# A change to a kernel

A Trainium2 kernel in Tile for eight cores. Each change is traced through the code before it is run; then its result is given, and at the end why.

## The inputs

From the reference program:

~~~python
kernel_name = 'mk_xattn_ffn_d1_seqx_r8_a23d23'
~~~

The reference program's inputs, by name, type and shape, before any split over the cores:

~~~text
x: bfloat16 [32, 64, 128]
ctx_1024: bfloat16 [32, 64, 128]
fside_BxSx3_0: bfloat16 [32, 64, 3]
L0_xattn_Wq: bfloat16 [128, 128]
L0_xattn_bq: bfloat16 [128]
L0_xattn_Wk: bfloat16 [128, 128]
L0_xattn_bk: bfloat16 [128]
L0_xattn_Wv: bfloat16 [128, 128]
L0_xattn_bv: bfloat16 [128]
L0_xattn_Wo: bfloat16 [128, 128]
L0_xattn_bo: bfloat16 [128]
L0_xattn_dist_emb: bfloat16 [33, 16]
L0_ffn_gate_wi: bfloat16 [128, 512]
L0_ffn_gate_bi: bfloat16 [512]
L0_ffn_gate_wo: bfloat16 [512, 128]
L0_ffn_gate_bo: bfloat16 [128]
L0_ffn_exp_wi: bfloat16 [8, 128, 512]
L0_ffn_exp_bi: bfloat16 [8, 512]
L0_ffn_exp_wo: bfloat16 [8, 512, 128]
L0_ffn_exp_bo: bfloat16 [8, 128]
~~~

## The kernel

This version passes the check below.

~~~python
import math
import ml_dtypes
import numpy as np
from concourse import bass, mybir
BF = mybir.dt.bfloat16
F16 = mybir.dt.float16
F32 = mybir.dt.float32
I32 = mybir.dt.int32
ACTF = mybir.ActivationFunctionType
ALU = mybir.AluOpType
AX = mybir.AxisListType
ET = mybir.EngineType
SELU_L = 1.0507009873554805
SELU_A = 1.6732632423543772
NB = 4
L = 64
D = 128
H = 16
HD = 8
E = 8
F = 512
FC = 4
NTOK = NB * L
C = 32
ISQ = 1.0 / math.sqrt(HD)
def input_shard_spec():
    ax = ("core_a", "core_b", "hbm")
    return {
        "x": (ax, None, None),
        "ctx_1024": (ax, None, None),
        "fside_BxSx3_0": (ax, None, None),
    }
def _consts():
    p = np.arange(128)
    thr = ((p % 32) + 1.0) ** 2 * (25.0 / 1024.0)
    h8 = (p[:, None] // HD) % 8 == np.arange(8)[None, :]
    mks = p[:, None] // 32 == np.arange(4)[None, :]
    iota = np.broadcast_to(np.arange(1, C + 1) - 512.0, (128, C))
    return np.concatenate(
        [thr[:, None], -(thr * (1 - 2.0 ** -21))[:, None], mks, h8, iota], axis=1
    ).astype(np.float32)
def bc(ap, axis, n):
    v = ap.unsqueeze(axis)
    shape = list(v.shape)
    shape[axis] = n
    return v.to_broadcast(shape)
def kernel(tc, ins, outs):
    nc = tc.nc
    out = outs[0]
    x, ctx, fs = ins["x"], ins["ctx_1024"], ins["fside_BxSx3_0"]
    de = ins["L0_xattn_dist_emb"]
    colf_d = nc.inline_tensor(_consts(), name="c_colf")
    DVE, ACT, PE, POOL = nc.vector, nc.scalar, nc.tensor, nc.gpsimd
    with (
        tc.sbuf_pool(name="c", bufs=1) as cp,
        tc.sbuf_pool(name="w", bufs=3) as wp,
        tc.psum_pool(name="ps", bufs=4) as pp,
        tc.manual_schedule(),
    ):
        def ct_(shape, dt, name):
            return cp.tile(shape, dt, name=name)
        def bank(name, pool=pp, tag="s"):
            return pool.tile([128, 512], F32, name=name, tag=tag)
        pq = ct_([128, 2, L, 3], BF, "pq")
        pk = ct_([128, 2, 3], BF, "pk")
        xt = ct_([128, 2, D], BF, "xt")
        xp = ct_([128, 2, D], BF, "xp")
        ct = ct_([128, 2, D], BF, "ct")
        colf = ct_([128, 14 + C], F32, "colf")
        Wq, Wk, Wv, Wo = [ct_([D, D], BF, n) for n in ("Wq", "Wk", "Wv", "Wo")]
        emb = ct_([128, 2 * H], BF, "emb")
        bz = ct_([128, 9, D], BF, "bz")
        brow = bz[:, 0:4, :]
        gbo, gbi, ebi, ebo, e0 = [bz[:, 4 + i, :] for i in range(5)]
        gwi = ct_([D, F], BF, "gwi")
        gwo = ct_([D, FC, D], BF, "gwo")
        ewi = ct_([D, E, F], BF, "ewi")
        ewo = ct_([D, E, FC, D], BF, "ewo")
        z = ct_([128, 512], BF, "z")
        DVE.memset(z[:], 0.0)
        DVE.memset(bz[:].rearrange("p a b -> p (a b)"), 0.0)
        DVE.memset(e0[0:1], 1.0)
        e0c = bc(e0, 1, 2)
        def pairv(ap):
            return ap[:, :, :].rearrange("b s d -> (b s) d").rearrange("(a p) d -> p a d", p=128)
        fsf = fs[:, :, :].rearrange("b k c -> (b k c)")
        sld, gld = nc.sync.dma_start, nc.gpsimd.dma_start
        n3 = L * 3
        fsb = fsf.rearrange("(a b f) -> b a f", b=2, f=n3)
        pqv = [pq[64 * hb:64 * hb + 64].rearrange("p a k c -> p a (k c)") for hb in range(2)]
        sld(out=pk[:], in_=fsf.rearrange("(a p c) -> p a c", p=128, c=3))
        sld(out=pqv[0], in_=bc(fsb[0], 0, 64))
        sld(out=xt[:], in_=pairv(x))
        sld(out=ct[:], in_=pairv(ctx))
        sld(out=Wk[:], in_=ins["L0_xattn_Wk"][:, :])
        sld(out=Wv[:], in_=ins["L0_xattn_Wv"][:, :])
        sld(out=colf[:], in_=colf_d[:, :])
        sld(out=Wq[:], in_=ins["L0_xattn_Wq"][:, :])
        sld(out=brow[0:1, 2, :], in_=ins["L0_xattn_bv"][:].unsqueeze(0))
        sld(out=brow[0:1, 0, :], in_=ins["L0_xattn_bq"][:].unsqueeze(0))
        sld(out=Wo[:], in_=ins["L0_xattn_Wo"][:, :])
        sld(out=gwi[:], in_=ins["L0_ffn_gate_wi"][:, :])
        sld(out=gwo[:], in_=ins["L0_ffn_gate_wo"][:, :].rearrange("(c p) h -> p c h", c=FC))
        sld(out=brow[0:1, 3, :], in_=ins["L0_xattn_bo"][:].unsqueeze(0))
        sld(out=gbi[0:FC], in_=ins["L0_ffn_gate_bi"][:].rearrange("(c p) -> c p", c=FC))
        sld(out=gbo[0:1], in_=ins["L0_ffn_gate_bo"][:].unsqueeze(0))
        sld(out=ebi[0:E * FC], in_=ins["L0_ffn_exp_bi"][:, :].rearrange("e (c p) -> (e c) p", c=FC))
        sld(out=ebo[0:E], in_=ins["L0_ffn_exp_bo"][:, :])
        sld(out=xp[:].rearrange("p a d -> p (a d)"), in_=x[:, :, :].rearrange("b s d -> (b s d)").rearrange("(p f) -> p f", p=128))
        for g in range(2):
            e2 = slice(4 * g, 4 * g + 4)
            sld(out=ewi[:, e2, :], in_=ins["L0_ffn_exp_wi"][e2, :, :].rearrange("e h f -> h e f"))
            sld(out=ewo[:, e2], in_=ins["L0_ffn_exp_wo"][e2, :, :].rearrange("e (c p) h -> p e c h", c=FC))
        lna = ct_([128, 1], F32, "lna")
        DVE.memset(lna[:], math.log(SELU_A))
        dummy = ct_([1, 1], F32, "dummy")
        ACT.activation(out=dummy[:], in_=lna[0:1, :], func=ACTF.Exp)
        mhalf = ct_([128, 2], F32, "mhalf")
        DVE.memset(mhalf[:], -0.5)
        vm = ct_([128, NB, 8, 18], F16, "vm")
        QB = ct_([128, 2, 2, 128], F16, "QB")
        DVE.memset(vm[:].rearrange("p a b c -> p (a b c)"), 0.0)
        DVE.memset(QB[:].rearrange("p a b c -> p (a b c)"), 0.0)
        for c in range(2):
            DVE.memset(vm[64 * c:64 * c + 64, :, :, 16 + c], 1.0)
        def heat(tile, n, w=512):
            for _ in range(n):
                PE.matmul(tile[:, 0:w], lhsT=z[:, 0:128], rhs=z[:, 0:w], start=True, stop=True, skip_group_check=True)
        one = ct_([128, 128], BF, "one")
        gld(out=pqv[1], in_=bc(fsb[1], 0, 64))
        POOL.memset(one[:], 1.0)
        id2 = ct_([128, 64], F16, "id2")
        POOL.affine_select(out=id2[:], in_=one[:, 0:64], pattern=[[-1, 64]], compare_op=ALU.is_equal, fill=0.0, base=0, channel_multiplier=1)
        POOL.affine_select(out=id2[:], in_=id2[:], pattern=[[-1, 64]], compare_op=ALU.not_equal, fill=1.0, base=-64, channel_multiplier=1)
        sel_w = ct_([128, L, 32], F16, "sel_w")
        ACT.copy(out=sel_w[:, 32:64], in_=bc(id2[:, 32:64], 2, 32))
        DVE.tensor_copy(out=sel_w[:, 0:32], in_=bc(id2[:, 0:32], 2, 32))
        ident = ct_([128, 128], BF, "ident")
        POOL.affine_select(out=ident[:], in_=one[:], pattern=[[-1, 128]], compare_op=ALU.is_equal, fill=0.0, base=0, channel_multiplier=1)
        gld(out=brow[0:1, 1, :], in_=ins["L0_xattn_bk"][:].unsqueeze(0))
        gld(out=emb[:], in_=bass.AP(de[:, :].tensor, 0, [[0, 4], [H, 32], [1, 2 * H]]))
        id16 = ct_([128, 128], F16, "id16")
        POOL.tensor_copy(out=id16[:], in_=ident[:])
        def mm(o, lhsT, rhs, start=False, stop=True):
            PE.matmul(o, lhsT=lhsT, rhs=rhs, start=start, stop=stop, skip_group_check=True)
        warm = bank("warm")
        heat(warm, 8)
        dif = ct_([128, 2, 3, L], F32, "dif")
        DVE.tensor_tensor(out=dif[:].rearrange("p a c k -> p a k c"), in0=pq[:], in1=bc(pk[:], 2, L), op=ALU.subtract)
        sq = ct_([128, 2, 3, L], F32, "sq")
        ACT.activation(out=sq[:], in_=dif[:], func=ACTF.Square)
        mv1 = ct_([128, 2, 2], F32, "mv1")
        rs1 = ct_([128, 2], F32, "rs1")
        st = [wp.tile([128, 6], F32, name="st") for _ in range(2)]
        for i in range(2):
            DVE.bn_stats(out=st[i][:], in_=xt[:, i, :])
        for i in range(2):
            DVE.bn_aggr(out=mv1[:, i, :], in_=st[i][:])
        s2 = ct_([128, 2, L], F32, "s2")
        DVE.tensor_tensor(out=s2[:], in0=sq[:, :, 0, :], in1=sq[:, :, 1, :], op=ALU.add)
        ve1 = ct_([128, 2], F32, "ve1")
        DVE.tensor_scalar(out=ve1[:], in0=mv1[:, :, 1], scalar1=1e-5, scalar2=None, op0=ALU.add)
        POOL.tensor_tensor(out=rs1[:], in0=ve1[:], in1=mhalf[:], op=ALU.pow)
        DVE.tensor_tensor(out=s2[:], in0=s2[:], in1=sq[:, :, 2, :], op=ALU.add)
        tp = pp.tile([128, 2, 128], BF, name="tp", tag="s")
        for i in range(2):
            PE.transpose(tp[:, i, :], ct[:, i, :], ident[:])
        ctT = ct_([128, NTOK], BF, "ctT")
        ACT.copy(out=ctT[:], in_=tp[:].rearrange("p a b -> p (a b)"))
        psk = bank("psk")
        mm(psk[:, 0:256], brow[:, 1, :], e0c, start=True)
        mm(psk[:, 0:256], Wk[:], ctT[:])
        kTs = ct_([128, 2, 2, L], F16, "kTs")
        psv = pp.tile([128, NB, D], F32, name="psv", tag="s")
        for b in range(NB):
            for c in range(2):
                mm(psv[64 * c:64 * c + 64, b, :], ctT[:, L * b:L * b + L], Wv[:], start=(b == 0))
        mm(psv[:], e0, bc(brow[:, 2, :], 1, NB))
        hl = ct_([128, 2, 2, L], F16, "hl")
        hs = ct_([128, 2, L], F16, "hs")
        DVE.tensor_scalar(out=hs[64:128], in0=s2[64:128], scalar1=30.0, scalar2=None, op0=ALU.min)
        DVE.tensor_scalar(out=hl[0:64, :, 0, :], in0=s2[0:64], scalar1=30.0, scalar2=None, op0=ALU.min)
        ACT.copy(out=hl[0:64, :, 1, :], in_=hs[64:128])
        for hh in range(2):
            for hb in range(2):
                ACT.copy(out=kTs[64 * hb:64 * hb + 64, hh], in_=psk[64 * hh:64 * hh + 64, 0:256].rearrange("p (a b k) -> p b a k", a=2, b=2)[:, hb])
        DVE.scalar_tensor_tensor(out=hl[64:128, :, 1, :], in0=s2[64:128], scalar=30.0, in1=hs[64:128], op0=ALU.min, op1=ALU.subtract)
        DVE.scalar_tensor_tensor(out=hl[64:128, :, 0, :], in0=s2[0:64], scalar=30.0, in1=hl[0:64, :, 0, :], op0=ALU.min, op1=ALU.subtract)
        KM = ct_([128, 8, 2, 2, L], F16, "KM")
        def kmask(eng, h):
            eng.tensor_scalar(out=KM[:, h].rearrange("p a b k -> p (a b k)"), in0=kTs[:].rearrange("p a b k -> p (a b k)"), scalar1=colf[:, 6 + h:7 + h], scalar2=None, op0=ALU.mult)
        embd = ct_([128, H], F32, "embd")
        POOL.tensor_tensor(out=embd[:], in0=emb[:, H:2 * H], in1=emb[:, 0:H], op=ALU.subtract)
        ebD = ct_([128, 4, H], F16, "ebD")
        POOL.tensor_tensor(out=ebD[:], in0=bc(embd[:], 1, 4), in1=bc(colf[:, 2:6], 2, H), op=ALU.mult)
        ebA = ct_([128, 4, H], F16, "ebA")
        POOL.tensor_scalar(out=ebA[:], in0=ebD[:], scalar1=0.5, scalar2=None, op0=ALU.mult)
        xn = ct_([128, 2, D], F16, "xn")
        for i in range(2):
            DVE.tensor_scalar(out=xn[:, i, :], in0=xt[:, i, :], scalar1=mv1[:, i, 0:1], scalar2=rs1[:, i:i + 1], op0=ALU.subtract, op1=ALU.mult)
        sel_tiles = {}
        def sel(st):
            pr, jq = st // 4, st % 4
            ps = pp.tile([128, 4, 128], F32, name="selp", tag="s")
            for jj in range(4):
                j = 4 * jq + jj
                mm(ps[:, jj, :], sel_w[:, 4 * j:4 * j + 4, :].rearrange("p a b -> p (a b)"), hl[:, pr, :, :].rearrange("p a b -> p (a b)"), start=True)
            sel_tiles[st] = ps
        oh_tiles = {}
        def step(st, act):
            oh = wp.tile([128, 4, 128], BF, name="oh", bufs=5)
            ps = sel_tiles[st]
            if act:
                ACT.activation(out=oh[:], in_=ps[:], func=ACTF.Sign, bias=colf[:, 1:2])
                oh_tiles[st] = (oh, ebA)
            else:
                DVE.tensor_scalar(out=oh[:], in0=ps[:], scalar1=colf[:, 0:1], scalar2=-0.5, op0=ALU.is_ge, op1=ALU.add)
                oh_tiles[st] = (oh, ebD)
        oT = ct_([128, 2, 128], F16, "oT")
        P = [wp.tile([128, H, L], F16, name="P") for _ in range(2)]
        pT = [wp.tile([128, 8, 128], F16, name="pT") for _ in range(2)]
        with tc.psum_pool(name="pb", bufs=2) as pb:
            S = [pb.tile([128, L, H], F32, name="S", tag="S") for _ in range(2)]
            def bias(st):
                pr, jq = st // 4, st % 4
                oh, eb = oh_tiles[st]
                for jj in range(4):
                    j = 4 * jq + jj
                    mm(S[pr][:, 4 * j:4 * j + 4, :].rearrange("p k h -> p (k h)"), oh[:, jj, :], eb[:].rearrange("p a h -> p (a h)"), start=(j % 8 == 0), stop=False)
            def scores(pr):
                for kh in range(2):
                    for hh in range(2):
                        mm(S[pr][:, 32 * kh:32 * kh + 32, 8 * hh:8 * hh + 8], QB[:, hh, pr, :],
                           KM[:, :, hh, pr, 32 * kh:32 * kh + 32].rearrange("p h k -> p k h"), stop=False)
            nm = {}
            def rowmax(pr):
                t = wp.tile([128, H], BF, name="nm", bufs=2)
                DVE.tensor_reduce(out=t[:], in_=S[pr][:].rearrange("p k h -> p h k"), axis=AX.X, op=ALU.max, negate=True)
                nm[pr] = t
            def submax(pr):
                for kh in range(2):
                    mm(S[pr][:, 32 * kh:32 * kh + 32, :].rearrange("p k h -> p (k h)"), ident[:], bc(nm[pr][:], 1, 32))
            def expo(pr, q):
                hs_ = slice(8 * q, 8 * q + 8)
                ACT.activation(out=P[pr][:, hs_, :], in_=S[pr][:, :, hs_].rearrange("p k h -> p h k"), func=ACTF.Exp)
            def ptrans(pr, q, n):
                b = bank("pt")
                heat(b, n)
                pt = b[:].bitcast(F16)[:, 0:512].rearrange("p (a b) -> p a b", b=128)
                for hp in range(4):
                    h0 = 8 * q + 2 * hp
                    PE.transpose(pt[:, hp, :], P[pr][:, h0:h0 + 2, :].rearrange("p a b -> p (a b)"), id16[:])
                return pt
            def pevac(pr, q, pt, eng):
                eng(out=pT[pr][:, 4 * q:4 * q + 4, :], in_=pt)
            def pvmm(pr, q, po):
                v = po[:, 0:144].rearrange("p (a c) -> p a c", c=18)
                for hp in range(4 * q, 4 * q + 4):
                    for hb in range(2):
                        mm(v[64 * hb:64 * hb + 64, hp, :], pT[pr][:, hp, 64 * hb:64 * hb + 64], vm[:, 2 * pr + hb, hp, :], start=(hp == 0))
            sel(0)
            step(0, True)
            tp = pp.tile([128, 2, 128], F16, name="tp", tag="s")
            for i in range(2):
                PE.transpose(tp[:, i, :], xn[:, i, :], id16[:])
            xnT = ct_([128, NTOK], F16, "xnT")
            ACT.copy(out=xnT[:], in_=tp[:].rearrange("p a b -> p (a b)"))
            sel(1)
            step(1, False)
            for c in range(2):
                ACT.copy(
                    out=vm[64 * c:64 * c + 64, :, :, 8 * c:8 * c + 8],
                    in_=psv[64 * c:64 * c + 64].rearrange("p b (hp two d) -> p b hp two d", two=2, d=8)[:, :, :, c, :])
            for h in range(3):
                kmask(POOL, h)
            for h in range(3, 6):
                kmask(DVE, h)
            sel(2)
            step(2, True)
            psq = [bank("psq") for _ in range(2)]
            for t in psq:
                mm(t[:, 0:256], Wq[:], xnT[:], start=True)
                mm(t[:, 0:256], brow[:, 0, :], e0c)
            for hb in range(2):
                for hh in range(2):
                    src = psq[hb][64 * hh:64 * hh + 64, 0:256].rearrange("p (a b k) -> p b a k", a=2, b=2)[:, hb]
                    dst = QB[64 * hb:64 * hb + 64, hh, :, 64 * hb:64 * hb + 64]
                    if hb == 0:
                        ACT.activation(out=dst, in_=src, func=ACTF.Copy, scale=ISQ)
                    else:
                        DVE.tensor_scalar(out=dst, in0=src, scalar1=ISQ, scalar2=None, op0=ALU.mult)
            for h in range(6, 8):
                kmask(DVE, h)
            bias(0)
            bias(1)
            sel(3)
            step(3, False)
            sel(4)
            step(4, True)
            bias(2)
            sel(5)
            step(5, False)
            sel(6)
            step(6, True)
            scores(0)
            bias(3)
            sel(7)
            step(7, True)
            rowmax(0)
            bias(4)
            bias(5)
            bias(6)
            scores(1)
            bias(7)
            submax(0)
            rowmax(1)
            expo(0, 0)
            expo(0, 1)
            b0 = bank("pt")
            heat(b0, 1)
            submax(1)
            pt0 = ptrans(0, 0, 0)
            pevac(0, 0, pt0, DVE.tensor_copy)
            expo(1, 0)
            expo(1, 1)
            pt1 = ptrans(0, 1, 0)
            pevac(0, 1, pt1, DVE.tensor_copy)
            pt2 = ptrans(1, 0, 0)
            po0 = bank("po")
            pvmm(0, 0, po0)
            pvmm(0, 1, po0)
            pevac(1, 0, pt2, DVE.tensor_copy)
            pt3 = ptrans(1, 1, 0)
        def attn_rc(v):
            rc = wp.tile([128, 8, 2], F32, name="rc")
            DVE.reciprocal(out=rc[:], in_=v[:, :, 16:18])
            return rc
        def attn_on(v, rc):
            on = wp.tile([128, H, HD], F16, name="on")
            DVE.tensor_tensor(out=on[:].rearrange("p (a c) d -> p a c d", c=2), in0=v[:, :, 0:16].rearrange("p a (c d) -> p a c d", c=2), in1=bc(rc[:], 3, HD), op=ALU.mult)
            return on
        def attn_out(pr, on):
            pst = pp.tile([128, 128], F16, name="pst", tag="s")
            PE.transpose(pst[:], on[:].rearrange("p a b -> p (a b)"), id16[:])
            ACT.copy(out=oT[:, pr, :], in_=pst[:])
        def oproj_pre(pr, n, pool):
            pw = bank("pw", pool, "w")
            heat(pw, n)
            mm(pw[:, 0:128], e0, brow[:, 3, :], start=True)
            mm(pw[:, 0:128], ident[:], xt[:, pr, :])
            return pw
        mv2 = ct_([128, 2, 2], F32, "mv2")
        rs2 = ct_([128, 2], F32, "rs2")
        xc = ct_([128, 2, D], F16, "xc")
        yn = ct_([128, 2, D], F16, "yn")
        ynT = ct_([128, 2, 128], F16, "ynT")
        bos = ct_([128, D], BF, "bos")
        bos8 = ct_([128, D], BF, "bos8")
        wvg = gwi[:].rearrange("p (c f) -> p f c", c=FC)
        def ln2_bn(pr, pw):
            st_ = wp.tile([128, 6], F32, name="st")
            DVE.bn_stats(out=st_[:], in_=pw[:, 0:128])
            return st_
        def ln2_rs(pr, st_):
            DVE.bn_aggr(out=mv2[:, pr, :], in_=st_[:])
            ve = wp.tile([128, 1], F32, name="ve")
            DVE.tensor_scalar(out=ve[:], in0=mv2[:, pr, 1:2], scalar1=1e-5, scalar2=None, op0=ALU.add)
            POOL.tensor_tensor(out=rs2[:, pr:pr + 1], in0=ve[:], in1=mhalf[:, 0:1], op=ALU.pow)
        def ln2_center(pr, pw):
            DVE.tensor_scalar(out=xc[:, pr, :], in0=pw[:, 0:128], scalar1=mv2[:, pr, 0:1], scalar2=None, op0=ALU.subtract)
        def ln2_diag(pr):
            dg = wp.tile([128, 128], F16, name="dg")
            DVE.tensor_scalar(out=dg[:], in0=id16[:], scalar1=rs2[:, pr:pr + 1], scalar2=None, op0=ALU.mult)
            return dg
        def ln2_T(pr, dg, n):
            pst = bank("pyn")
            heat(pst, n)
            mm(pst[:, 0:128], xc[:, pr, :], dg[:], start=True)
            ACT.copy(out=ynT[:, pr, :], in_=pst[:, 0:128])
        def ln2_yn(pr):
            POOL.tensor_scalar(out=yn[:, pr, :], in0=xc[:, pr, :], scalar1=rs2[:, pr:pr + 1], scalar2=None, op0=ALU.mult)
        pc = tc.psum_pool(name="pc", bufs=2)
        with pc as pc:
            def gate_pre(pr, n, pool=pc, tag="h"):
                ph = [bank("ph", pool, tag) for _ in range(2)]
                heat(ph[0], n)
                for a in range(2):
                    mm(ph[a][:, 0:256], gbi, bc(ident[:, 2 * a:2 * a + 2], 2, 128), start=True)
                return ph
            def gate_mm(pr, ph):
                for c in range(FC):
                    mm(ph[c // 2][:, 128 * (c % 2):128 * (c % 2) + 128], wvg[:, :, c], ynT[:, pr, :])
            def gate_exp(pr, ph, a):
                ex = wp.tile([128, 256], F16, name="ex2", bufs=4)
                ACT.activation(out=ex[:], in_=ph[a][:, 0:256], func=ACTF.Exp, bias=lna[:])
                return ex
            def gate_relu(pr, ph, a):
                rl = wp.tile([128, 256], F16, name="rl2", bufs=4)
                DVE.tensor_scalar(out=rl[:], in0=ph[a][:, 0:256], scalar1=0.0, scalar2=None, op0=ALU.max)
                return rl
            def gate_em(pr, ex):
                em = [wp.tile([128, 256], F16, name="em2", bufs=4) for _ in range(2)]
                for a in range(2):
                    DVE.tensor_scalar(out=em[a][:], in0=ex[a][:], scalar1=SELU_A, scalar2=-SELU_A, op0=ALU.min, op1=ALU.add)
                return em
            def gate_out(pr, rl, em, n):
                pg = bank("pg")
                heat(pg, n)
                mm(pg[:, 0:128], e0, bos[:], start=True)
                for src, c in [(rl, 2), (rl, 3), (rl, 0), (rl, 1), (em, 0), (em, 1), (em, 2), (em, 3)]:
                    mm(pg[:, 0:128], src[c // 2][:, 128 * (c % 2):128 * (c % 2) + 128], gwo[:, c, :])
                return pg
            POOL.tensor_scalar(out=bos[:], in0=gbo, scalar1=1.0 / SELU_L, scalar2=None, op0=ALU.mult)
            POOL.tensor_scalar(out=bos8[:], in0=ebo, scalar1=1.0 / SELU_L, scalar2=None, op0=ALU.mult)
            v0 = po0[:, 0:144].rearrange("p (a c) -> p a c", c=18)
            rc0 = attn_rc(v0)
            DVE.tensor_copy(out=pT[1][:, 4:8, :], in_=pt3)
            on0 = attn_on(v0, rc0)
            pw0 = oproj_pre(0, 0, pc)
            pw1 = oproj_pre(1, 0, pc)
            ph0 = gate_pre(0, 0)
            po1 = bank("po")
            pvmm(1, 0, po1)
            pvmm(1, 1, po1)
            attn_out(0, on0)
            v1 = po1[:, 0:144].rearrange("p (a c) -> p a c", c=18)
            rc1 = attn_rc(v1)
            on1 = attn_on(v1, rc1)
            mm(pw0[:, 0:128], oT[:, 0, :], Wo[:])
            attn_out(1, on1)
            bn0 = ln2_bn(0, pw0)
            ln2_rs(0, bn0)
            ln2_center(0, pw0)
            mm(pw1[:, 0:128], oT[:, 1, :], Wo[:])
            bn1 = ln2_bn(1, pw1)
            dg0 = ln2_diag(0)
            ln2_rs(1, bn1)
            ln2_center(1, pw1)
            ln2_T(0, dg0, 2)
            ph1 = gate_pre(1, 0, pp, "s")
            pe = [bank("pe", pc, "w") for _ in range(2)]
            def pev(g):
                return pe[g][:].rearrange("p (e c s) -> p e c s", e=4, c=FC)
            for g in range(2):
                mm(pe[g][:], ebi, bc(ident[:, 16 * g:16 * g + 16], 2, C), start=True)
            gate_mm(0, ph0)
            dg1 = ln2_diag(1)
            ex0a = gate_exp(0, ph0, 0)
            rl0b = gate_relu(0, ph0, 1)
            ln2_T(1, dg1, 1)
            ex0b = gate_exp(0, ph0, 1)
            rl0a = gate_relu(0, ph0, 0)
            gate_mm(1, ph1)
            ln2_yn(0)
            ln2_yn(1)
            em0 = gate_em(0, (ex0a, ex0b))
            ex1a = gate_exp(1, ph1, 0)
            rl1b = gate_relu(1, ph1, 1)
            pg0 = gate_out(0, (rl0a, rl0b), em0, 0)
            ex1b = gate_exp(1, ph1, 1)
            rl1a = gate_relu(1, ph1, 0)
            em1 = gate_em(1, (ex1a, ex1b))
            pg1 = gate_out(1, (rl1a, rl1b), em1, 0)
            mk = ct_([128, 2, E], F16, "mk")
            pos = ct_([128, 2, E], F32, "pos")
            cnt = ct_([1, 1], I32, "cnt")
            Pm = ct_([128, 2, E, C], F16, "Pm")
            PmW = ct_([128, 2, E, C], BF, "PmW")
            we = ct_([128, 2, E], F32, "we")
            m8 = ct_([128, 2, 8], F32, "m8")
            den = ct_([128, 2], F32, "den")
            lg = ct_([128, 2, E], F32, "lg")
            rden = ct_([128, 2], F32, "rden")
            idE = ct_([128, E, C], BF, "idE")
            tri = ct_([128, 128], F16, "tri")
            POOL.affine_select(out=tri[:], in_=one[:], pattern=[[1, 128]], compare_op=ALU.is_ge, fill=0.0, base=0, channel_multiplier=-1)
            POOL.affine_select(out=tri[:], in_=tri[:], pattern=[[1, 128]], compare_op=ALU.not_equal, fill=-511.0, base=0, channel_multiplier=-1)
            POOL.tensor_copy(out=idE[:], in_=bc(ident[:, 0:E], 2, C))
            def route_mask(i, pg):
                DVE.max(out=m8[:, i, :], in_=pg[:, 0:128])
                ACT.copy(out=lg[:, i, :], in_=pg[:, 0:E])
                DVE.tensor_scalar(out=mk[:, i, :], in0=lg[:, i, :], scalar1=m8[:, i, 1:2], scalar2=None, op0=ALU.is_ge)
            def route_pos(i):
                ppos = bank("ppos")
                mm(ppos[:, 0:E], tri[:], mk[:, i, :], start=True)
                if i == 1:
                    mm(ppos[:, 0:E], one[:], mk[:, 0, :])
                return ppos
            def route_slots(i, ppos):
                DVE.tensor_tensor(out=Pm[:, i], in0=bc(colf[:, 14:14 + C], 1, E), in1=bc(ppos[:, 0:E], 2, C), op=ALU.is_equal)
            def route_w(i, pg):
                DVE.tensor_tensor(out=den[:, i:i + 1], in0=m8[:, i, 0:1], in1=m8[:, i, 1:2], op=ALU.add)
                DVE.reciprocal(out=rden[:, i:i + 1], in_=den[:, i:i + 1])
                DVE.tensor_scalar(out=we[:, i, :], in0=lg[:, i, :], scalar1=rden[:, i:i + 1], scalar2=SELU_L, op0=ALU.mult, op1=ALU.mult)
                POOL.tensor_tensor(out=PmW[:, i], in0=Pm[:, i], in1=bc(we[:, i, :], 2, C), op=ALU.mult)
            route_mask(0, pg0)
            ppos0 = route_pos(0)
            route_mask(1, pg1)
            ppos1 = route_pos(1)
            route_slots(0, ppos0)
            py = []
            oTp = oT[:].rearrange("p a t -> p (a t)").rearrange("p (t two) -> p two t", two=2)
            for i in range(2):
                t = bank("py", pc, "h")
                mm(t[:, 0:128], e0, brow[:, 3, :], start=True)
                mm(t[:, 0:128], ident[:], xp[:, i, :])
                mm(t[:, 0:128], oTp[:, i, :], Wo[:])
                py.append(t)
            pxg = [bank("pxg") for _ in range(2)]
            for g in range(2):
                mm(pxg[g][:, 0:128], yn[:, 0, :], Pm[:, 0, 4 * g:4 * g + 4, :].rearrange("p e s -> p (e s)"), start=True)
            route_slots(1, ppos1)
            for g in range(2):
                mm(pxg[g][:, 0:128], yn[:, 1, :], Pm[:, 1, 4 * g:4 * g + 4, :].rearrange("p e s -> p (e s)"))
            xg = ct_([128, 2, 4, C], F16, "xg")
            pcnt = bank("pcnt")
            for i in range(2):
                mm(pcnt[:, 0:E], one[:], mk[:, i, :], start=(i == 0))
            ACT.copy(out=pos[:, 0, :], in_=ppos0[:, 0:E])
            ACT.copy(out=pos[:, 1, :], in_=ppos1[:, 0:E])
            DVE.tensor_copy(out=xg[:, 0].rearrange("p a b -> p (a b)"), in_=pxg[0][:, 0:128])
            ACT.copy(out=xg[:, 1].rearrange("p a b -> p (a b)"), in_=pxg[1][:, 0:128])
            route_w(0, pg0)
            route_w(1, pg1)
            DVE.tensor_reduce(out=cnt[:], in_=pcnt[0:1, 0:E], axis=AX.X, op=ALU.max)
            over = nc.values_load(cnt[0:1, 0:1], min_val=0, max_val=NTOK, skip_runtime_bounds_check_because="a count of at most 256 tokens, used in one comparison only")
            for g in range(2):
                for e4 in range(4):
                    e = 4 * g + e4
                    wv = ewi[:, e, :].rearrange("p (c f) -> p f c", c=FC)
                    for c in range(FC):
                        mm(pev(g)[:, e4, c, :], wv[:, :, c], xg[:, g, e4, :])
            pog = []
            for g in range(2):
                po = bank("pog")
                mm(po[:, 0:128], idE[:, 4 * g:4 * g + 4, :].rearrange("p a b -> p (a b)"), bos8[:], start=True)
                pog.append(po)
            def ffn2(g, h, last):
                hv = h[:].rearrange("p (e c s) -> p e c s", e=4, c=FC)
                for e4 in range(4):
                    e = 4 * g + e4
                    for c in range(FC):
                        mm(pog[g][32 * e4:32 * e4 + 32, 0:128], hv[:, e4, c, :], ewo[:, e, c, :])
            ex, em, rl = [[wp.tile([128, 512], F16, name=n + "e", bufs=2) for _ in range(2)] for n in ("ex", "em", "rl")]
            for g in range(2):
                ACT.activation(out=ex[g][:], in_=pe[g][:], func=ACTF.Exp, bias=lna[:])
            ACT.activation(out=rl[1][:], in_=pe[1][:], func=ACTF.Relu)
            DVE.tensor_scalar(out=em[0][:], in0=ex[0][:], scalar1=SELU_A, scalar2=-SELU_A, op0=ALU.min, op1=ALU.add)
            DVE.scalar_tensor_tensor(out=rl[0][:], in0=pe[0][:], scalar=0.0, in1=em[0][:], op0=ALU.max, op1=ALU.add)
            DVE.tensor_scalar(out=em[1][:], in0=ex[1][:], scalar1=SELU_A, scalar2=-SELU_A, op0=ALU.min, op1=ALU.add)
            pmt = pp.tile([128, 2, 2, 128], BF, name="pmt", tag="s")
            for i in range(2):
                for g in range(2):
                    PE.transpose(pmt[:, g, i, :], PmW[:, i, 4 * g:4 * g + 4, :].rearrange("p e s -> p (e s)"), ident[:])
            PmT = ct_([128, 2, NTOK], BF, "PmT")
            ACT.copy(out=PmT[:], in_=pmt[:].rearrange("p g i t -> p g (i t)"))
            og = ct_([128, 2, D], F16, "og")
            ffn2(0, rl[0], True)
            ffn2(1, rl[1], False)
            ffn2(1, em[1], True)
            DVE.tensor_copy(out=og[:, 0, :], in_=pog[0][:, 0:128])
            ACT.copy(out=og[:, 1, :], in_=pog[1][:, 0:128])
            for g in range(2):
                for i in range(2):
                    mm(py[i][:, 0:128], PmT[:, g, :].rearrange("p (t two) -> p two t", two=2)[:, i, :], og[:, g, :])
            with tc.If(over > C):
                with tc.For_i(0, NTOK // C - 1):
                    DVE.tensor_scalar(out=pos[:], in0=pos[:], scalar1=-float(C), scalar2=None, op0=ALU.add)
                    DVE.tensor_tensor(
                        out=Pm[:], in0=bc(bc(colf[:, 14:14 + C], 1, E), 1, 2), in1=bc(pos[:], 3, C), op=ALU.is_equal)
                    DVE.tensor_tensor(out=PmW[:], in0=Pm[:], in1=bc(we[:], 3, C), op=ALU.mult)
                    for g in range(2):
                        for i in range(2):
                            mm(pe[g][:, 0:128], yn[:, i, :], Pm[:, i, 4 * g:4 * g + 4, :].rearrange("p e s -> p (e s)"), start=(i == 0))
                        DVE.tensor_copy(out=xg[:, g].rearrange("p a b -> p (a b)"), in_=pe[g][:, 0:128])
                    for i in range(2):
                        for g in range(2):
                            PE.transpose(pmt[:, g, i, :], PmW[:, i, 4 * g:4 * g + 4, :].rearrange("p e s -> p (e s)"), ident[:])
                    DVE.tensor_copy(out=PmT[:], in_=pmt[:].rearrange("p g i t -> p g (i t)"))
                    for g in range(2):
                        mm(pe[g][:], ebi, bc(ident[:, 16 * g:16 * g + 16], 2, C), start=True)
                        for e4 in range(4):
                            e = 4 * g + e4
                            wv = ewi[:, e, :].rearrange("p (c f) -> p c f", c=FC)
                            for c in range(FC):
                                mm(pev(g)[:, e4, c, :], wv[:, c, :], xg[:, g, e4, :])
                        ACT.activation(out=ex[g][:], in_=pe[g][:], func=ACTF.Exp, bias=lna[:])
                        DVE.tensor_scalar(out=em[g][:], in0=ex[g][:], scalar1=SELU_A, scalar2=-SELU_A, op0=ALU.min, op1=ALU.add)
                        DVE.scalar_tensor_tensor(out=rl[g][:], in0=pe[g][:], scalar=0.0, in1=em[g][:], op0=ALU.max, op1=ALU.add)
                        mm(pog[g][:, 0:128], idE[:, 4 * g:4 * g + 4, :].rearrange("p a b -> p (a b)"), bos8[:], start=True)
                        ffn2(g, rl[g], True)
                        DVE.tensor_copy(out=og[:, g, :], in_=pog[g][:, 0:128])
                        for i in range(2):
                            mm(py[i][:, 0:128], PmT[:, g, :].rearrange("p (t two) -> p two t", two=2)[:, i, :], og[:, g, :])
            y = ct_([128, 2 * D], BF, "y")
            DVE.tensor_copy(out=y[:, 0:D], in_=py[0][:, 0:128])
            ACT.copy(out=y[:, D:2 * D], in_=py[1][:, 0:128])
        every = ct_([128, 8, 2 * D], BF, "every")
        with tc.collective(replica_groups=[list(range(8))], shared_outs=[every[:]], sems=1) as cc:
            (recv,) = cc.sems
            cc.remote_dma_broadcast_einops(every[:], y[:], remote_sem=recv, repeat="R p f -> S p R f")
            cc.wait_inc(recv, 16, acquire=[every[:]])
        ov = out[:, :, :].rearrange("b s d -> (b s d)").rearrange("(r p f) -> p r f", r=8, p=128)
        nc.sync.dma_start(out=ov, in_=every[:])
~~~

## The check

Each version is built for the chip and then run in the instruction-level simulator with its race detector on. The run must end, and the outputs must be finite and agree with the reference within bounds. A version can fail by a data race, a semaphore race, a deadlock, NaN or inf, wrong values, a read of memory that it has not written, or a refusal by the build. The simulator fills memory that was never written with NaN and refuses most reads of bytes that still belong to an earlier tile. Tile gives a tile its slot at its first write; tiles of one tag take their slots in the order in which the code first writes them, while other ready work may be reordered; a deadlock over slots is found when the kernel is built.

## Change 1, to the kernel above

~~~diff
--- before.py
+++ after.py
@@ -1,6 +1,7 @@
 import math
 import ml_dtypes
 import numpy as np
+from concourse.libnrt import PhysicalAddress, get_dma_mask_from_physical, logical_to_physical_core_id
 from concourse import bass, mybir
 BF = mybir.dt.bfloat16
 F16 = mybir.dt.float16
@@ -523,7 +524,6 @@
             route_w(0, pg0)
             route_w(1, pg1)
             DVE.tensor_reduce(out=cnt[:], in_=pcnt[0:1, 0:E], axis=AX.X, op=ALU.max)
-            over = nc.values_load(cnt[0:1, 0:1], min_val=0, max_val=NTOK, skip_runtime_bounds_check_because="a count of at most 256 tokens, used in one comparison only")
             for g in range(2):
                 for e4 in range(4):
                     e = 4 * g + e4
@@ -555,6 +555,7 @@
             PmT = ct_([128, 2, NTOK], BF, "PmT")
             ACT.copy(out=PmT[:], in_=pmt[:].rearrange("p g i t -> p g (i t)"))
             og = ct_([128, 2, D], F16, "og")
+            over = nc.values_load(cnt[0:1, 0:1], min_val=0, max_val=NTOK, skip_runtime_bounds_check_because="a count of at most 256 tokens, used in one comparison only")
             ffn2(0, rl[0], True)
             ffn2(1, rl[1], False)
             ffn2(1, em[1], True)
@@ -598,7 +599,16 @@
         every = ct_([128, 8, 2 * D], BF, "every")
         with tc.collective(replica_groups=[list(range(8))], shared_outs=[every[:]], sems=1) as cc:
             (recv,) = cc.sems
-            cc.remote_dma_broadcast_einops(every[:], y[:], remote_sem=recv, repeat="R p f -> S p R f")
-            cc.wait_inc(recv, 16, acquire=[every[:]])
+            for arm in tc.SwitchCoreId([mybir.EngineType.Pool], n=256):
+                rank = arm.logical % 8
+                node = arm.node_id_4
+                phys = [logical_to_physical_core_id(arm.logical - rank + r, node, trn_type="TRN2") for r in range(8)]
+                masks = [get_dma_mask_from_physical(p, phys[0]) for p in phys]
+                root = PhysicalAddress.from_phys(phys[0], node_id=node)
+                cc.remote_dma(
+                    every[:, rank, :], y[:], remote_sem=recv,
+                    pid=root.pnc, routing_id=root.rid, dma_engine_mask=masks[rank])
+                if rank == 0:
+                    cc.wait_inc(recv, sum(bin(m).count("1") for m in masks), acquire=[every[:]])
         ov = out[:, :, :].rearrange("b s d -> (b s d)").rearrange("(r p f) -> p r f", r=8, p=128)
         nc.sync.dma_start(out=ov, in_=every[:])
~~~

### Trace

1. The hunks in order.
   - The import adds `PhysicalAddress`, `get_dma_mask_from_physical` and `logical_to_physical_core_id`. It touches no memory.
   - `over = nc.values_load(cnt[0:1, 0:1], ...)` leaves its place after the `cnt` reduction and goes after the `og` tile, before `ffn2(0, rl[0], True)`. It touches `cnt` and engine registers.
   - The broadcast of `y` and `cc.wait_inc(recv, 16, ...)` are replaced by a switch on Pool with 256 arms. Each arm holds one `cc.remote_dma` into `every[:, rank, :]`, and a wait appears only under `if rank == 0`. This touches `y`, `every` and `recv`.

2. The moved load: does `cnt` still hold the count at the new place? Its writer is `DVE.tensor_reduce(out=cnt[:], in_=pcnt[0:1, 0:E], ...)`, which stays where it was. `cnt` is a `[1, 1]` I32 tile in pool `c` with `bufs=1` and its own name, so no later tile shares its slot. The lines between the old and new places write `pe`, `pog`, `ex`, `em`, `rl`, `pmt` and `PmT`, and none writes `cnt`. The closing line is the unchanged reduction, with the tile dependency it gives the load.

3. Does the later load reach its use in time, and does it tie engines in a cycle? The first use of `over` is `with tc.If(over > C)`, after the three `ffn2` calls, the two `og` copies and the `py` matmuls. The load still precedes it. The load needs only the DVE reduction, which needs `pcnt`, which needs `mk`. All of these are issued earlier on their engines, and none needs anything issued after the load. No cycle forms.

4. New operands: is a DMA from `y` into `every` legal? `y` is `[128, 256]` BF in SBUF. `every[:, rank, :]` is `[128, 256]` BF inside `[128, 8, 256]`, at byte `512 * rank` of each partition's 4096-byte row. Both sides take partitions from dim 0, hold 128 of them, and stay in range: rank 0 covers bytes 0 to 511, rank 3 covers 1536 to 2047, rank 7 covers 3584 to 4095. The dtypes agree, so nothing is cast, and no PSUM is touched.

5. Who is addressed? In an arm, `rank = arm.logical % 8`, and `phys` is built for logical ids `arm.logical - rank + r`. For logical 0, rank is 0 and the ids are 0 to 7. For logical 3, rank is 3 and the ids are again 0 to 7. Logical 7 gives the same, and logical 13 gives rank 5 and ids 8 to 15. `root` is always built from `phys[0]`, and `pid=root.pnc, routing_id=root.rid` names it. Each core therefore makes one transfer, to rank 0 of its group. Unlike the old `repeat="R p f -> S p R f"`, no transfer goes to ranks 1 to 7.

6. Can rank 0's wait pass early or never? Sender r uses `masks[rank]`, made from `phys[r]` and `phys[0]`. Rank 0 waits for `sum(bin(m).count("1") for m in masks)` over the same eight masks. With one increment per set engine bit, sender contributions and target are equal by construction. The old 16 for eight senders fits two per sender. The Trainium skill's DMA page says each participating engine's last descriptor is a strongly ordered +1, so the full sum means all the data has landed. The inside of `remote_dma` is not printed, but the printed sum matches the masks in use. All eight writers and a single threshold share `recv`; since the target is the complete total, no subset can meet it. On rank 0 this closes.

7. Do the eight transfers overlap at the root? Their destination slices are the eight disjoint 512-byte ranges of step 4. On rank 0, `acquire=[every[:]]` precedes the final `nc.sync.dma_start(out=ov, in_=every[:])`, so that read is ordered after all eight. The source `y` has its two halves written by the DVE and ACT copies just before, and the send names `y[:]`, so it depends on both. Nothing rewrites `y` afterwards.

8. Which bytes does the final store read on ranks 1 to 7? The store stands outside the switch and has no rank condition, so every core runs it. It reads all of `every`: 8 slices of 256 elements per partition. Writers of `every` in the whole kernel: before the change, the broadcast into each core's copy; after it, only `cc.remote_dma(every[:, rank, :], ...)` addressed to the root. For rank 3, its own send writes slice 3 of rank 0's copy, and rank 3's local copy receives nothing. The same holds for rank 1 and rank 7. No memset of `every` exists, and naming it in `shared_outs` stores no data.

9. Could a wait or a local write close this? `cc.wait_inc` is under `if rank == 0`, so the other ranks wait for no arrival, and no arrival exists. Their store to `out` covers the full output, since `ov` spans `r=8, p=128` and all of f. `every` is a fresh pool tile, so the bytes are simulator fill, NaN, unless they alias an earlier tile; pool `c` has `bufs=1` and the name is unique, so they are fill. Seven of the eight cores thus place NaN over their whole `out`.

10. Does a printed line exempt the outputs of ranks 1 to 7? `input_shard_spec` shards only inputs. The original delivered the full output to all eight cores. The check says outputs must be finite. Whether only core 0's output is compared is not printed, and that is the one opening for a pass.

11. Weighing. The moved load, slice bounds, root selection, increment total and rank 0's acquire all close. The remaining fault is certain on every schedule: on ranks 1 to 7 the final store copies never-written `every` to `out`. Because the fill is NaN and the bytes belong to no earlier tile, it should show as non-finite output rather than a refused read. The forecast is a failure with NaN in the outputs of the non-root cores, with some doubt over whether those outputs are examined.

Verdict before the run: it produces NaN or inf (chance of passing: 36 in 100).

### Result

The version read memory that it had not written, or went out of bounds.

~~~text
concourse.bass_interp.WorkerFailure: Worker process crashed during simulation: 2 (exit code 1), 4 (exit code 1), 5 (exit code 1), 6 (exit code 1), 8 (exit code 1)
Worker 2 raised RuntimeError: Attempt to read data for sbuf tensor every_864 (id: 117) accessed memory that's uninitialized
(The other workers' errors are in this exception's `raised`, and on stderr.)
~~~

## Why change 1 failed

Another version passed the same check. Against the failing version:

~~~diff
--- before.py
+++ after.py
@@ -124,6 +124,8 @@
         DVE.memset(QB[:].rearrange("p a b c -> p (a b c)"), 0.0)
         for c in range(2):
             DVE.memset(vm[64 * c:64 * c + 64, :, :, 16 + c], 1.0)
+        every = ct_([128, 8, 2 * D], BF, "every")
+        DVE.memset(every[:].rearrange("p a b -> p (a b)"), 0.0)
         def heat(tile, n, w=512):
             for _ in range(n):
                 PE.matmul(tile[:, 0:w], lhsT=z[:, 0:128], rhs=z[:, 0:w], start=True, stop=True, skip_group_check=True)
@@ -596,7 +598,6 @@
             y = ct_([128, 2 * D], BF, "y")
             DVE.tensor_copy(out=y[:, 0:D], in_=py[0][:, 0:128])
             ACT.copy(out=y[:, D:2 * D], in_=py[1][:, 0:128])
-        every = ct_([128, 8, 2 * D], BF, "every")
         with tc.collective(replica_groups=[list(range(8))], shared_outs=[every[:]], sems=1) as cc:
             (recv,) = cc.sems
             for arm in tc.SwitchCoreId([mybir.EngineType.Pool], n=256):
~~~

The rule comes from the check and the message: a `dma_start` that reads never-written SBUF is refused. Each arm's only transfer is `cc.remote_dma(every[:, rank, :], y[:], ...)`, and it goes to `pid=root.pnc`, where `root` is built from `phys[0]`. So rank 0 receives eight slices of 256 elements per partition, and ranks 1 to 7 receive none. The old `repeat="R p f -> S p R f"` broadcast had filled `every` on all eight cores.

`nc.sync.dma_start(out=ov, in_=every[:])` stands after the switch with no rank condition. On a non-root core it reads 8 × 256 elements per partition that nothing wrote, and `every_864` is reported as uninitialized. The wait cannot help: `cc.wait_inc` only declares a count, and the join pads the other arms up to it without moving data.

In the repair, hunk 1 writes zeros to all of `every` on each core, and hunk 2 removes the later creation. The same transfers and store remain in the passing kernel, and there the memset gives the store written bytes to read. This silences the refusal: by the code, ranks 1 to 7 now store zeros, and the check passed.

A chip has no such check in the printed text. It would likely store stale bytes on ranks 1 to 7, whose outputs that pass shows need not match the reference. Not run.

On a chip. Only the checker objects to this; by the code and the pages no harm to the result on a chip follows (not run).

The trace in hindsight. The cause was right, and step 8 decided it: ranks 1 to 7 store an `every` that nothing wrote. The predicted symptom was wrong in two steps. Step 9, "Seven of the eight cores thus place NaN over their whole `out`": the read was refused first, and five workers are listed as crashed. Step 11, "should show as non-finite output rather than a refused read": the message is a refused read of uninitialized `every_864`.

Step 10's doubt is largely settled: the passing version leaves zeros on ranks 1 to 7, so those outputs are not held to the reference. But step 10 was false in calling that doubt "the one opening for a pass": the simulator refuses the read itself, whether or not those outputs are compared. Step 6 rested on the unprinted inside of `remote_dma` for its increments. The trace named no second fault.

To carry over. When a broadcast becomes a gather to one root, check every read of the destination buffer that still runs on all ranks: a non-root core needs a write of those bytes before it, or the read needs a rank condition that keeps it to the root.
